# A change to a kernel

A Trainium2 kernel in raw Bass for eight cores. Each change is traced through the code before it is run; then its result is given, and at the end why.

## The inputs

From the reference program:

~~~python
kernel_name = 'mk_seq_postln_d1_jaxref_2048_fbcebd'
def setup_inputs(seed: int = 0):
    np.random.seed(seed)
    _w = jnp.asarray
    def _L0_attn_setup():
        import jax, jax.numpy as jnp
        import numpy as np
        D_MODEL = 2048
        N_HEADS = 16
        HEAD_DIM = D_MODEL // N_HEADS
        NEG_BIG = -1e+30
        key = jax.random.key(seed)
        ks = jax.random.split(key, 9)
        B, T = (2, 2048)
        s_in = 1.0 / np.sqrt(D_MODEL)
        s_hd = 1.0 / np.sqrt(D_MODEL)
        return {'q_input': jax.random.normal(ks[0], (B, T, D_MODEL), dtype=jnp.float32), 'Wq': jax.random.normal(ks[1], (D_MODEL, D_MODEL), dtype=jnp.float32) * s_in, 'bq': jnp.zeros((D_MODEL,), dtype=jnp.float32), 'Wk': jax.random.normal(ks[2], (HEAD_DIM, D_MODEL), dtype=jnp.float32) * s_in, 'bk': jnp.zeros((HEAD_DIM,), dtype=jnp.float32), 'Wv': jax.random.normal(ks[3], (HEAD_DIM, D_MODEL), dtype=jnp.float32) * s_in, 'bv': jnp.zeros((HEAD_DIM,), dtype=jnp.float32), 'Wo': jax.random.normal(ks[4], (D_MODEL, D_MODEL), dtype=jnp.float32) * s_hd, 'bo': jnp.zeros((D_MODEL,), dtype=jnp.float32)}
    _L0_attn_in = _L0_attn_setup()
    def _L0_ffn_setup():
        import jax, jax.numpy as jnp
        import numpy as np
        B, S, D, H = (4, 2048, 2048, 8192)
        def fwht(x):
            orig_shape = x.shape
            n = orig_shape[-1]
            x = x.reshape(-1, n)
            h = 1
            while h < n:
                xb = x.reshape(-1, n // (2 * h), 2, h)
                a = xb[:, :, 0, :]
                b = xb[:, :, 1, :]
                x = jnp.stack([a + b, a - b], axis=2).reshape(-1, n)
                h *= 2
            scale = jnp.asarray(1.0 / np.sqrt(n), dtype=x.dtype)
            return (x * scale).reshape(orig_shape)
        key = jax.random.key(seed)
        kx, k1, k2, k3 = jax.random.split(key, 4)
        x = jax.random.normal(kx, (B, S, D), dtype=jnp.float32)
        W1 = jax.random.normal(k1, (H, D), dtype=jnp.float32) * (1.0 / np.sqrt(D))
        W2 = jax.random.normal(k2, (D, H), dtype=jnp.float32) * (1.0 / np.sqrt(H))
        W3 = jax.random.normal(k3, (H, D), dtype=jnp.float32) * (1.0 / np.sqrt(D))
        return {'x': x, 'W1': W1, 'W2': W2, 'W3': W3}
    _L0_ffn_in = _L0_ffn_setup()
    _d = {
        "L0_attn_q_input": _L0_attn_in["q_input"],
        "L0_attn_Wq": _L0_attn_in["Wq"],
        "L0_attn_bq": _L0_attn_in["bq"],
        "L0_attn_Wk": _L0_attn_in["Wk"],
        "L0_attn_bk": _L0_attn_in["bk"],
        "L0_attn_Wv": _L0_attn_in["Wv"],
        "L0_attn_bv": _L0_attn_in["bv"],
        "L0_attn_Wo": _L0_attn_in["Wo"],
        "L0_attn_bo": _L0_attn_in["bo"],
        "L0_ffn_W1": _L0_ffn_in["W1"],
        "L0_ffn_W2": _L0_ffn_in["W2"],
        "L0_ffn_W3": _L0_ffn_in["W3"],
    }
    _x0 = _d["L0_attn_q_input"]
    _d["L0_attn_q_input"] = jax.random.normal(jax.random.fold_in(jax.random.key(seed), 1), (2, 4096, 2048), dtype=_x0.dtype)
    del _x0
    return _d
~~~

## The kernel

This version passes the check below. Parts that the changes do not touch are left out, as marked.

~~~python
import contextlib
import numpy as np
import ml_dtypes
import concourse.bass as bass
import concourse.mybir as mybir
from concourse.alu_op_type import AluOpType as ALU
from concourse.bass_utils import run_bass_kernel_spmd
F32 = mybir.dt.float32
BF16 = mybir.dt.bfloat16
U8 = mybir.dt.uint8
I32 = mybir.dt.int32
AF = mybir.ActivationFunctionType
AX = mybir.AxisListType
B, T, D, HN, HD, HF = 2, 4096, 2048, 16, 128, 8192
DC = D // 128
J = 8
NG = 4
SC = float(1.0 / np.sqrt(128.0))
FW = float(1.0 / np.sqrt(8192.0))
EPS_LN = 1.0e-5
SUM_LOW = float(np.float32(1e-20).view(np.int32))
SUM_HIGH = float(np.float32(1e20).view(np.int32))
def build_program():
    nc = bass.Bass("TRN2", target_bir_lowering=False)
    XBT = nc.dram_tensor("XBT", [D, T], BF16, kind="ExternalInput")
    XW = nc.dram_tensor("XW", [128, DC * 1536], BF16, kind="ExternalInput")
    XOWN = nc.dram_tensor("XOWN", [1024, D], F32, kind="ExternalInput")
    WQH = nc.dram_tensor("WQH", [12, 128, DC * 128], BF16, kind="ExternalInput")
    WKS = nc.dram_tensor("WKS", [128, DC * 128], BF16, kind="ExternalInput")
    WVS = nc.dram_tensor("WVS", [128, DC * 128], BF16, kind="ExternalInput")
    WOS = nc.dram_tensor("WOS", [4, 128, 16 * 512], BF16, kind="ExternalInput")
    W1S = nc.dram_tensor("W1S", [64, 128, DC * 128], BF16, kind="ExternalInput")
    W3S = nc.dram_tensor("W3S", [64, 128, DC * 128], BF16, kind="ExternalInput")
    W2S = nc.dram_tensor("W2S", [4, 32, 128, 1024], BF16, kind="ExternalInput")
    BQC = nc.dram_tensor("BQC", [128, 16], F32, kind="ExternalInput")
    BKC = nc.dram_tensor("BKC", [128, 1], F32, kind="ExternalInput")
    BVR = nc.dram_tensor("BVR", [128, 128], F32, kind="ExternalInput")
    BOR = nc.dram_tensor("BOR", [128, D], F32, kind="ExternalInput")
    CONSTI = nc.dram_tensor("CONSTI", [128, 256], BF16, kind="ExternalInput")
    MASKI = nc.dram_tensor("MASKI", [128, 128], BF16, kind="ExternalInput")
    EPSI = nc.dram_tensor("EPSI", [128, 2], F32, kind="ExternalInput")
    OUT = nc.dram_tensor("OUT", [J, 128, D], F32, kind="ExternalOutput")
    X1D = nc.dram_tensor("X1D", [J, 128, D], F32)
    stack = contextlib.ExitStack()
    with stack:
        ent = stack.enter_context
        def sem(name):
            return ent(nc.semaphore(name))
        GA = ent(nc.sbuf_tensor("GA", [128, 209920], U8))
        CB = ent(nc.sbuf_tensor("CB", [128, 256], BF16))
        BQ = ent(nc.sbuf_tensor("BQ", [128, 16], F32))
        BK = ent(nc.sbuf_tensor("BK", [128, 1], F32))
        BVB = ent(nc.sbuf_tensor("BVB", [128, 128], F32))
        RS = ent(nc.sbuf_tensor("RS", [128, 136], F32))
        BAD = ent(nc.sbuf_tensor("BAD", [128, 4], F32))
        BADB = ent(nc.sbuf_tensor("BADB", [128, 2], BF16))
        FLAG = ent(nc.sbuf_tensor("FLAG", [128, 1], I32))
        LNS = ent(nc.sbuf_tensor("LNS", [128, 256], F32))
        EPSB = ent(nc.sbuf_tensor("EPSB", [128, 2], F32))
        PS = ent(nc.psum_tensor("PS", [128, 4096], F32))
        pb = [PS[:, i * 512:i * 512 + 512] for i in range(8)]
        dCB = sem("dCB")
        dMask = sem("dMask")
        dBQ = sem("dBQ")
        dEPS = sem("dEPS")
        dBK = sem("dBK")
        dBV = sem("dBV")
        dBO = sem("dBO")
        dWK = sem("dWK")
        dWV = sem("dWV")
        dXW = [sem("dXW%d" % i) for i in range(16)]
        dWQH = [sem("dWQH%d" % i) for i in range(6)]
        dXTB = [sem("dXTB%d" % i) for i in range(3)]
        dR = [sem("dR%d" % i) for i in range(8)]
        dWO = [sem("dWO%d" % i) for i in range(4)]
        dAT = [sem("dAT%d" % i) for i in range(2)]
        dX1T = sem("dX1T")
        dW1 = [sem("dW1%d" % i) for i in range(3)]
        dW3 = [sem("dW3%d" % i) for i in range(3)]
        dX1W = sem("dX1W")
        dX1R = sem("dX1R")
        dW2 = [sem("dW2%d" % i) for i in range(16)]
        dOUTL = sem("dOUTL")
        dOUTR = sem("dOUTR")
        tK = sem("tK")
        tV = sem("tV")
        tQ = sem("tQ")
        tQK = sem("tQK")
        tAV = sem("tAV")
        tAT = sem("tAT")
        tO = sem("tO")
        tG = sem("tG")
        tL = sem("tL")
        tH = sem("tH")
        tW2 = sem("tW2")
        tDend = sem("tDend")
        vQ = sem("vQ")
        vV = sem("vV")
        vWarm = sem("vWarm")
        vInit = sem("vInit")
        vSum = sem("vSum")
        vRec = sem("vRec")
        vAN = sem("vAN")
        vAT = sem("vAT")
        vO = sem("vO")
        vBN = sem("vBN")
        vAggr = sem("vAggr")
        vNM = sem("vNM")
        vHM = sem("vHM")
        vX1 = sem("vX1")
        vBf = sem("vBf")
        vLast = sem("vLast")
        vD = sem("vD")
        vBN2 = sem("vBN2")
        vAggr2 = sem("vAggr2")
        vNeg2 = sem("vNeg2")
        vNM2 = sem("vNM2")
        sK = sem("sK")
        sQ = sem("sQ")
        sE = sem("sE")
        sLn = sem("sLn")
        sRs = sem("sRs")
        sSil = sem("sSil")
        sHid = sem("sHid")
        sLn2 = sem("sLn2")
        sRs2 = sem("sRs2")
        sNB2 = sem("sNB2")
        sNM2 = sem("sNM2")
        pMask = sem("pMask")
        pBO = sem("pBO")
        vBad = sem("vBad")
        tBad = sem("tBad")
        vFlag = sem("vFlag")
        tM = sem("tM")
        vM = sem("vM")
        vSplit = sem("vSplit")
        tSh = sem("tSh")
        vSh = sem("vSh")
        vSet = sem("vSet")
        zStopped = sem("zStopped")
        zCleared = sem("zCleared")
        block = ent(nc.Block())
        GB = GA.bitcast(BF16)
        GF = GA.bitcast(F32)
        def vb(off, n):
            return GB[:, off // 2: off // 2 + n]
        def vf(off, n):
            return GF[:, off // 4: off // 4 + n]
        O_R = 0
        O_WO = 65536
        O_B = 131072
        O_C = 163840
        O_KT = 163840
        O_VP = 172032
        O_MASK = 180736
        O_PB = 181248
        O_AN = 191488
        O_SAFE = 193536
        O_BO = 197632
        O_XTM = 205824
        O_XTB = 0
        O_WK = 49152
        O_WQ = 57344
        O_XW = 81920
        R = vf(O_R, J * D)
        kT = vb(O_KT, 4096)
        VW = 136
        vP = vb(O_VP, 32 * VW)
        vP3 = vP.rearrange("p (s x) -> p s x", x=VW)
        maskP = vb(O_MASK, 128)
        NP = 10
        pbuf = [vb(O_PB + i * 1024, 512) for i in range(NP)]
        attn = [vb(O_AN + i * 1024, 512) for i in range(2)]
        bo = vf(O_BO, 2048)
        x1tm = vb(O_XTM, 2048)
        q5 = vb(O_B, DC * 1024).rearrange("p (k g x h) -> p k g x h", k=J, g=NG, h=4)
        q4r = vb(O_B, DC * 1024).rearrange("p (k g x) -> p k g x", k=J, g=NG)
        x1T4 = vb(O_B, DC * 1024).rearrange("p (k c x) -> p k c x", k=J, c=DC)
        woB = [vb(O_WO + i * 16384, 8192) for i in range(4)]
        wkB = vb(O_WK, 2048)
        wvB = vb(O_WK + 4096, 2048)
        xtb = [vb(O_XTB + i * 16384, 8192) for i in (1, 2, 0)]
        wqh = [vb(O_WQ + i * 4096, 2048) for i in range(6)]
        xw3 = vb(O_XW, DC * 1536).rearrange("p (c x) -> p c x", c=DC)
        w1b = [vb(O_C + i * 4096, 2048) for i in range(3)]
        w3b = [vb(O_C + 12288 + i * 4096, 2048) for i in range(3)]
        O_SIL = O_C + 24576
        silu = [vf(O_SIL + i * 2048, 512) for i in range(2)]
        hbuf = [vb(O_SIL + 4096 + i * 1024, 512) for i in range(2)]
        bfX = vf(O_SIL + 6144, 1024)
        bfY = vf(O_SIL + 10240, 1024)
        O_SPARE = O_SIL + 14336
        O_W2 = O_SIL + 16384
        NW2 = 16
        w2b = [vb(o, 1024) for o in
               [O_W2, O_W2 + 2048]
               + [O_C + sl * 4096 + o for sl in (1, 2, 0) for o in (0, 2048, 12288, 14336)]
               + [O_SIL, O_SIL + 2048]]
        O_HID = [(O_WO, O_R), (O_WO + 32768, O_R + 32768)]
        def hid_off(t, th):
            return O_HID[th][t // 32] + t % 32 * 1024
        def sum_off(i, th):
            return O_HID[th][0] + i * 2048
        def diff_off(i, th):
            if i > 0:
                return O_HID[th][1] + (i - 1) * 2048
            return O_SPARE if th == 0 else O_HID[0][1] + 15 * 2048
        def out_tile(m_at, th):
            i, r = m_at // 4, m_at % 4
            return (sum_off(i, th) if r < 2 else diff_off(i, th)) + r % 2 * 1024
        O_X1 = [O_B + k * 8192 for k in range(4)] + [O_WO + k * 8192 for k in range(4)]
        x1 = [vf(o, 2048) for o in O_X1]
        maskA = vb(O_SAFE, 128)
        negm = vb(O_SAFE + 256, 512)
        ones32 = vb(O_SAFE + 1280, 128)
        split = vb(O_SAFE + 1536, 128).rearrange("p (j i) -> p j i", j=4)
        maxima = vf(O_SAFE + 1792, 32).rearrange("p (j b) -> p j b", j=4)
        rest = vf(O_SAFE + 1920, 4)
        IDN = CB[:, 0:128]
        H128 = CB[:, 128:256]
        NU = J * NG
        def n_exp(k, g):
            return NG * 4 * (k * (k + 1) // 2) + g * 4 * (k + 1)
        tiles = [(k, g, it) for k in range(J) for g in range(NG) for it in range(4 * (k + 1))]
        NT = len(tiles)
        def score_bank(n):
            return (0, 1, 7)[n % 3]
        def p_tile(n):
            return pbuf[n % NP]
        def quarter_of(k, it):
            return max(0, it - 4 * k)
        def n_diag(k, g, it):
            return 4 * (k * NG + g) + it - 4 * k + 1
        def av_bank(u):
            return 2 + 2 * (u % 2)
        NL = 12
# ... lines 237 to 240 left out
        def use_of(n):
            t, th = units[n]
            return t if t < 64 - NL or th == 0 else t + NL
        def last_unit(use):
            return max(n for n in range(128) if use_of(n) == use)
        def g_bank(n):
            return (2, 4, 0, 6)[n % 4]
        LAG = 3
        UT = 2 * NG
        def turn_after(u):
            return n_exp(*divmod(u + 1, NG)) + (3, 4, 5, 5, 5, 5, 5, 5)[u]
        def kv_at(blk, v, i, safe):
            if safe:
                return -1
            t = 1 + 10 * (blk - 6) + 5 * v
            return t + (4 * i // 64 if v else 4 * i // 16)
        def o_from(k):
            return 26 + 78 * k
        def o_at(k, i):
            if k < J - 2:
                return o_from(k) + 70 * i // 64 + 2 * (i // 16)
            return o_from(k) + 74 * i // 32 + 2 * (i // 16) if i < 32 else NT
        def o_bank(k, oc):
            if k < J - 2:
                return 6
            return (6, 6, 6, 0)[oc] if k == J - 2 else (1, 7, 6, 0)[oc]
        def rstd_at(k):
            return o_from(k) + 78
        def norm_at(k):
            n = o_from(k) + 80
            while tiles[n][2] < 2 or tiles[n][2] >= 4 * tiles[n][0] - 3:
                n += 1
            return n
        def load_at(nn):
            k, g, it = tiles[nn]
            if k == 2 and it == 4:
                return 2 + g
            return 6 + g if k == 3 and g < 2 and it == 9 else None
        def bo_at(nn):
            k, g, it = tiles[nn]
            if k in (1, 2) and it == 1:
                return 4 * (k - 1) + g
            if k in (3, 4) and it in (1, 3, 5, 7) and 4 * (k - 3) + g < 6:
                return 8 + 4 * (4 * (k - 3) + g) + it // 2
            return None
        def q_bank(h):
            return 2 * h if h < 4 else 2 * (h % 2)
        def k_bank(blk):
            return 6 if blk >= 6 else 4 + 2 * (blk % 2)
        def v_bank(blk):
            return 6 if blk >= 6 else 5 + 2 * (blk % 2)
        def row_stats(k):
            return LNS[:, k * 32:k * 32 + 32]
        def d_bank(ps_, tt):
            return (0, 1, 6, 7)[tt] if ps_ % 2 else 2 + tt
        ACOLS = 640
        def pieces(k):
            return [(640, 2048)] if k < 7 else [(640, 1344), (1344, 2048)]
        def heads(t):
            return t.rearrange("p (h x) -> p h x", h=4)
        def tensor_program(e, safe):
            def mm(out, lhsT, rhs, start, stop, tp=None):
                if tp is None:
                    return e.matmul(out, lhsT, rhs, start=start, stop=stop,
                                    skip_group_check=True)
                return e.matmul(out, lhsT, rhs, start=start, stop=stop,
                                skip_group_check=True, tile_position=tp)
            def q_mm(h, c, w):
                for th in range(2):
                    m = mm(pb[q_bank(h) + th][:], w, xw3[:, c, th * 512:th * 512 + 512],
                           c == 0, c == DC - 1)
                if c == DC - 1:
                    m.then_inc(tQ, 1)
            def q_head(h):
                e.wait_ge(dWQH[(h - 4) % 6], 16 * ((h - 4) // 6 + 1))
                e.wait_ge(sQ, h - 3 if h < 6 else h - 1)
                e.wait_ge(vQ, h - 3 if h < 6 else h - 1)
                for c in range(DC):
                    q_mm(h, c, wqh[(h - 4) % 6][:, c * 128:c * 128 + 128])
            def k_mm(blk, c):
                m = mm(pb[k_bank(blk)][:], wkB[:, c * 128:c * 128 + 128],
                       xtb[blk % 3][:, c * 512:c * 512 + 512], c == 0, c == DC - 1)
                if c == DC - 1:
                    m.then_inc(tK, 1)
            def v_mm(blk, i):
                kt, c = i // 16, i % 16
                m = mm(pb[v_bank(blk)][:, kt * 128:kt * 128 + 128],
                       xtb[blk % 3][:, c * 512 + kt * 128:c * 512 + kt * 128 + 128],
                       wvB[:, c * 128:c * 128 + 128], c == 0, c == DC - 1)
                if i == 63:
                    m.then_inc(tV, 1)
# ... lines 332 to 367 left out
            def turn(u):
                e.wait_ge(vAN, u + 1)
                for j in range(4):
                    m = mm(pb[av_bank(u)][:, j * 128:j * 128 + 128],
                           attn[u % 2][:, j * 128:j * 128 + 128], IDN, True, True)
                m.then_inc(tAT, 1)
# ... lines 374 to 433 left out
            def maxima_of(k, g):
# ... lines 435 to 453 left out
                e.wait_ge(vSh, u + 1)
            e.wait_ge(dCB, 16)
            e.wait_ge(vInit, 1)
            e.wait_ge(sQ, 16)
# ... lines 458 to 494 left out
            def chain(n, w, bank):
                th = units[n][1]
                for c in range(DC):
                    m = mm(pb[bank][:], w[:, c * 128:c * 128 + 128],
                           x1T4[:, 4 * th:4 * th + 4, c, :], c == 0, c == DC - 1)
                return m
            def h128(n):
                e.wait_ge(vHM, n + 1)
                mm(pb[g_bank(n)][:], H128, hbuf[n % 2], True, True).then_inc(tH, 1)
# ... lines 504 to 520 left out
            def down(ps_, i, tt):
                if (ps_, tt) == (7, 3):
                    down_part(ps_, i, tt, 0, 256, pb[7][:, 0:256])
                    down_part(ps_, i, tt, 256, 512, pb[2][:, 0:256])
                else:
                    down_part(ps_, i, tt, 0, 512, pb[d_bank(ps_, tt)][:])
# ... lines 527 to 567 left out
        def vector_program(e, safe):
            e.memset(vf(O_PB, 256), 0.0).then_inc(vWarm, 1)
            e.memset(vP3[:, :, 128:129], 1.0).then_inc(vInit, 1)
            def q_out(h):
                e.wait_ge(tQ, h + 1)
                e.tensor_scalar_add(q5[:, 4:8, h // 4, :, h % 4], heads(pb[q_bank(h) + 1]),
                                    BQ[:, h:h + 1]).then_inc(vQ, 1)
            def v_out(blk):
                e.wait_ge(tV, blk + 1)
                e.tensor_add(vP3[:, 4 * blk:4 * blk + 4, 0:128], heads(pb[v_bank(blk)]),
                             BVB[:].unsqueeze(1).to_broadcast([128, 4, 128])).then_inc(vV, 1)
# ... lines 579 to 605 left out
            def turned(u):
                k, g = u // NG, u % NG
                e.wait_ge(tAT, u + 1)
                e.tensor_copy(q4r[:, k, g, :], pb[av_bank(u)][:]).then_inc(vAT, 1)
            def o_out(k, oc):
                r = R[:, k * 2048 + oc * 512:k * 2048 + oc * 512 + 512]
                st = row_stats(k)
                e.wait_ge(pBO, 4 * k + oc + 1)
                e.wait_ge(tO, 4 * k + oc + 1)
                e.tensor_add(r, pb[o_bank(k, oc)][:], r).then_inc(vO, 1)
                e.wait_ge(vO, 4 * k + oc + 1)
                e.bn_stats(st[:, oc * 6:oc * 6 + 6], r).then_inc(vBN, 1)
                if oc == 3:
                    e.wait_ge(vBN, 4 * k + 4)
                    e.bn_aggr(st[:, 24:26], st[:, 0:24]).then_inc(vAggr, 1)
            def norm(k):
                st = row_stats(k)
                e.wait_ge(sRs, k + 1)
                e.wait_ge(dX1T, 16 * k)
                e.tensor_scalar(x1tm, R[:, k * 2048:k * 2048 + 2048], st[:, 24:25], st[:, 27:28],
                                op0=ALU.subtract, op1=ALU.mult).then_inc(vNM, 1)
            def beside(nn):
                for blk in (6, 7):
                    if kv_at(blk, 1, 63, safe) == nn:
                        v_out(blk)
                for k in range(J - 1):
                    for oc in range(4):
                        if o_at(k, 16 * oc + 15) == nn:
                            o_out(k, oc)
                    if k < J - 2 and norm_at(k) == nn:
                        norm(k)
# ... lines 637 to 690 left out
            if not safe:
# ... lines 692 to 698 left out
                e.wait_ge(vBad, 3)
                e.tensor_scalar(BAD[:, 2:3], BAD[:, 0:1], SUM_HIGH, None, op0=ALU.is_gt).then_inc(vBad, 1)
                e.tensor_scalar(BAD[:, 3:4], BAD[:, 1:2], SUM_LOW, None, op0=ALU.is_lt).then_inc(vBad, 1)
                e.wait_ge(vBad, 5)
                e.tensor_add(BADB[:, 0:1], BAD[:, 2:3], BAD[:, 3:4]).then_inc(vBad, 1)
            def residual(k):
                st = row_stats(k)
                r = R[:, k * 2048:k * 2048 + 2048]
                e.wait_ge(vNM, k + 1)
                e.tensor_scalar(r, r, st[:, 24:25], st[:, 27:28],
                                op0=ALU.subtract, op1=ALU.mult).then_inc(vX1, 1)
            done = 0
            def eight(i, th, q):
# ... lines 712 to 714 left out
                X = bfX.rearrange("p (t x) -> p t x", t=8)
                Xp = bfX.rearrange("p (a b x) -> p a b x", a=2, b=2)
                Yp = bfY.rearrange("p (a b x) -> p a b x", a=2, b=2)
                Y = bfY.rearrange("p (t x) -> p t x", t=8)
# ... lines 719 to 731 left out
            def four(h, j, th):
                nonlocal done
                v = vb(O_HID[th][h], 16384).rearrange("p (a j x) -> p a j x", a=4, j=8)[:, :, j, :]
                X = bfX.rearrange("p (a x) -> p a x", a=4)
# ... lines 736 to 744 left out
            def two(i, th):
                nonlocal done
                a = vb(sum_off(i, th), 1024)
                b = vb(O_HID[th][1] + i * 2048, 1024)
                e.wait_ge(vBf, done)
                if 16 * th + i > 0:
                    e.wait_ge(vLast, 16 * th + i)
                e.tensor_sub(vb(diff_off(i, th), 1024), a, b).then_inc(vBf, 1)
                e.tensor_add(a, a, b).then_inc(vLast, 1)
                done += 1
# ... lines 755 to 783 left out
            def add_stats(ps_, tt, c0, c1, ps, nth, into):
                k, dq = 4 * (ps_ // 4) + tt, ps_ % 4
                r = x1[k][:, dq * 512 + c0:dq * 512 + c1]
                e.tensor_add(r, ps, r).then_inc(vD, 1)
                e.wait_ge(vD, nth)
                e.bn_stats(into, r).then_inc(vBN2, 1)
            def stats2(k, i):
                return row_stats(k if k < 7 else 0)[:, 6 * i:6 * i + 6]
# ... lines 792 to 806 left out
            def normalise(k):
                st = row_stats(k)
                all_stats = st[:, 0:24] if k < 7 else row_stats(0)[:, 0:30]
                e.wait_ge(vBN2, 16 * (k // 4) + 12 + k % 4 + 1 + (k == 7))
                e.bn_aggr(st[:, 24:26], all_stats).then_inc(vAggr2, 1)
                e.wait_ge(vAggr2, k + 1)
                e.tensor_scalar_mul(st[:, 28:29], st[:, 24:25], -1.0).then_inc(vNeg2, 1)
                e.wait_ge(sRs2, k + 1)
                for c0, c1 in pieces(k):
                    x = x1[k][:, c0:c1]
                    e.tensor_scalar(x, x, st[:, 24:25], st[:, 27:28],
                                    op0=ALU.subtract, op1=ALU.mult).then_inc(vNM2, 1)
# ... lines 819 to 850 left out
            def q_out(h):
                e.wait_ge(tQ, h + 1)
                e.activation(q5[:, 0:4, h // 4, :, h % 4], heads(pb[q_bank(h)]), AF.Identity,
                             bias=BQ[:, h:h + 1]).then_inc(sQ, 1)
            def k_out(blk):
                e.wait_ge(tK, blk + 1)
                e.activation(kT[:, blk * 512:blk * 512 + 512], pb[k_bank(blk)][:], AF.Identity,
                             bias=BK[:]).then_inc(sK, 1)
# ... lines 859 to 874 left out
            def rstd(k):
                st = row_stats(k)
                e.wait_ge(vAggr, k + 1)
                e.activation(st[:, 26:27], st[:, 25:26], AF.Ln, bias=EPSB[:, 1:2]).then_inc(sLn, 1)
                e.wait_ge(sLn, k + 1)
                e.activation(st[:, 27:28], st[:, 26:27], AF.Exp, scale=-0.5).then_inc(sRs, 1)
            e.wait_ge(dEPS, 16)
            if safe:
                k_out(6)
                k_out(7)
            for k in range(J):
                for g in range(NG):
                    u = k * NG + g
                    for it in range(4 * (k + 1)):
                        nn = n_exp(k, g) + it
                        c0 = 128 * quarter_of(k, it)
                        e.wait_ge(tQK, nn + 1)
                        if nn >= NP:
                            e.wait_ge(tAV, nn - NP + 1)
                        e.activation(p_tile(nn)[:, c0:512], pb[score_bank(nn)][:, c0:512], AF.Exp,
                                     scale=SC).then_inc(sE, 1)
                        for blk in (6, 7):
                            if kv_at(blk, 0, 15, safe) == nn:
                                k_out(blk)
                        for kn in range(J - 2):
                            if rstd_at(kn) == nn:
                                rstd(kn)
            rstd(6)
            rstd(7)
            def hid_out(n):
                t, th = units[n]
                e.wait_ge(tH, n + 1)
                if (t, th) == (32, 0):
                    e.wait_ge(dX1W, 128)
                e.activation(vb(hid_off(t, th), 512), pb[g_bank(n)][:], AF.Identity,
                             scale=FW).then_inc(sHid, 1)
            for n in range(128):
                e.wait_ge(tG, n + 1)
                if n >= 2:
                    e.wait_ge(vHM, n - 1)
                e.activation(silu[n % 2], pb[g_bank(n)][:], AF.Silu).then_inc(sSil, 1)
                if n > 0:
                    hid_out(n - 1)
            def normalise(k):
                st = row_stats(k)
                x = x1[k][:, 0:ACOLS]
                e.wait_ge(vAggr2, k + 1)
                e.activation(st[:, 26:27], st[:, 25:26], AF.Ln, bias=EPSB[:, 1:2]).then_inc(sLn2, 1)
                e.wait_ge(sLn2, k + 1)
                e.activation(st[:, 27:28], st[:, 26:27], AF.Exp, scale=-0.5).then_inc(sRs2, 1)
                e.wait_ge(sRs2, k + 1)
                e.wait_ge(vNeg2, k + 1)
                e.activation(st[:, 29:30], st[:, 28:29], AF.Identity,
                             scale=st[:, 27:28]).then_inc(sNB2, 1)
                e.wait_ge(sNB2, k + 1)
                e.activation(x, x, AF.Identity, bias=st[:, 29:30],
                             scale=st[:, 27:28]).then_inc(sNM2, 1)
                e.wait_ge(sNM2, k + 1)
                e.dma_start(OUT[k][:, 0:ACOLS], x).then_inc(dOUTL, 16)
            def last_half():
                for k in range(4, 8):
                    normalise(k)
                e.wait_ge(dOUTL, 16 * 8)
            hid_out(127)
            for k in range(4):
                normalise(k)
            if safe:
                last_half()
            else:
                with e.If(is_bad(e)):
                    last_half()
                    restart(e)
                    scalar_program(e, True)
                with e.Else():
                    last_half()
        def gpsimd_program(e, safe):
            e.wait_ge(dXW[8], 16)
            e.dma_start(BQ[:], BQC[:]).then_inc(dBQ, 16)
            e.dma_start(BK[:], BKC[:]).then_inc(dBK, 16)
            e.dma_start(BVB[:], BVR[:]).then_inc(dBV, 16)
            e.dma_start(maskP, MASKI[:]).then_inc(dMask, 16)
            e.dma_start(EPSB[:], EPSI[:]).then_inc(dEPS, 16)
            e.dma_start(CB[:], CONSTI[:]).then_inc(dCB, 16)
            e.wait_ge(dXW[12], 16)
            for h in range(4, 16):
                if h >= 7:
                    e.wait_ge(tQ, h - 3)
                e.dma_start(wqh[(h - 4) % 6], WQH[h - 4]).then_inc(dWQH[(h - 4) % 6], 16)
            e.dma_start(bo, BOR[:]).then_inc(dBO, 16)
            e.wait_ge(dBO, 16)
            def r_load(k):
                e.dma_start(R[:, k * 2048:k * 2048 + 2048],
                            XOWN[k * 128:k * 128 + 128, :]).then_inc(dR[k], 16)
            e.wait_ge(dMask, 16)
            e.wait_ge(tV, 6)
            r_load(0)
            r_load(1)
            for nn in range(NT):
                k, g, it = tiles[nn]
                if load_at(nn) is not None:
                    e.wait_ge(tV, 8)
                    r_load(load_at(nn))
                if it >= 4 * k:
                    q0 = 128 * quarter_of(k, it)
                    p = p_tile(nn)[:, q0:q0 + 128]
                    e.wait_ge(sE, nn + 1)
                    e.tensor_tensor(p, p, maskP, op=ALU.mult).then_inc(pMask, 1)
                if bo_at(nn) is not None:
                    kr, oc = bo_at(nn) // 4, bo_at(nn) % 4
                    r = R[:, kr * 2048 + oc * 512:kr * 2048 + oc * 512 + 512]
                    if oc == 0:
                        e.wait_ge(dR[kr], 16)
                    e.tensor_add(r, r, bo[:, oc * 512:oc * 512 + 512]).then_inc(pBO, 1)
            for k in range(8):
                e.wait_ge(vX1, k + 1)
                e.dma_start(X1D[k], R[:, k * 2048:k * 2048 + 2048]).then_inc(dX1W, 16)
            e.wait_ge(dX1W, 128)
            e.wait_ge(tL, 128)
            for k in range(4):
                e.dma_start(x1[k], X1D[k]).then_inc(dX1R, 16)
            e.wait_ge(dX1R, 64)
            e.wait_ge(tW2, 128)
            for k in range(4, 8):
                e.dma_start(x1[k], X1D[k]).then_inc(dX1R, 16)
            if not safe:
                with e.If(is_bad(e)):
                    restart(e)
                    gpsimd_program(e, True)
        def sync_program(e, safe):
            for c in range(DC):
                e.dma_start(xw3[:, c, :], XW[:, c * 1536:c * 1536 + 1536]).then_inc(dXW[c], 16)
            e.dma_start(wkB, WKS[:]).then_inc(dWK, 16)
            e.dma_start(wvB, WVS[:]).then_inc(dWV, 16)
            for blk in range(8):
                if blk >= 3:
                    e.wait_ge(tV, blk - 2)
                src = XBT.rearrange("(c p) s -> p c s", p=128)[:, :, blk * 512:blk * 512 + 512]
                e.dma_start(xtb[blk % 3].rearrange("p (c s) -> p c s", c=16), src
                            ).then_inc(dXTB[blk % 3], 16)
            for u in range(UT, NU):
                e.wait_ge(vAN, u + 1)
                e.dma_start_transpose(q4r[:, u // NG, u % NG, :].rearrange("p (j x) -> p j x", j=4),
                                      attn[u % 2]).then_inc(dAT[u % 2], 16)
                for k in range(J - 2):
                    if n_exp(*divmod(u + 1, NG)) <= norm_at(k) < n_exp(*divmod(u + 2, NG)):
                        e.wait_ge(vNM, k + 1)
                        e.dma_start_transpose(x1T4[:, k], x1tm).then_inc(dX1T, 16)
            def w_load(use):
                e.dma_start(w1b[use % 3], W1S[wuse[use]]).then_inc(dW1[use % 3], 16)
                e.dma_start(w3b[use % 3], W3S[wuse[use]]).then_inc(dW3[use % 3], 16)
            e.wait_ge(tAV, NT)
            e.wait_ge(dAT[1], 16 * (NU - UT) // 2)
            w_load(0)
            w_load(1)
            for k in range(J - 2, J):
                e.wait_ge(vNM, k + 1)
                e.dma_start_transpose(x1T4[:, k], x1tm).then_inc(dX1T, 16)
            w_load(2)
            def w2_load(pair):
                dq, mp = (pair // 32) % 4, pair % 32
                e.dma_start(w2b[pair % NW2], W2S[dq, mp]).then_inc(dW2[pair % NW2], 16)
            for use in range(3, 52 + 24):
                n = last_unit(use - 3)
                e.wait_ge(tG, n + 1)
                e.dma_start(w1b[use % 3], W1S[wuse[use]]).then_inc(dW1[use % 3], 16)
                e.wait_ge(tL, n + 1)
                e.dma_start(w3b[use % 3], W3S[wuse[use]]).then_inc(dW3[use % 3], 16)
                if use == 70:
                    w2_load(0)
                    w2_load(1)
            for use in range(73, 76):
                e.wait_ge(tL, last_unit(use) + 1)
                for pair in range(4 * (use - 73) + 2, 4 * (use - 73) + 6):
                    w2_load(pair)
            e.wait_ge(vHM, 128)
            for pair in range(14, NW2):
                w2_load(pair)
            def store(k):
                for i, (c0, c1) in enumerate(pieces(k)):
                    e.wait_ge(vNM2, k + i + 1)
                    e.dma_start(OUT[k][:, c0:c1], x1[k][:, c0:c1]).then_inc(dOUTR, 16)
            for pair in range(NW2, 192):
                e.wait_ge(tW2, pair - NW2 + 1)
                w2_load(pair)
                if pair == 176:
                    for k in range(4):
                        store(k)
            def last_quarter():
                for pair in range(192, 256):
                    e.wait_ge(tW2, pair - NW2 + 1)
                    w2_load(pair)
                for k in range(4, 8):
                    store(k)
                e.wait_ge(dOUTR, 16 * 9)
            if safe:
                last_quarter()
            else:
                with e.If(is_bad(e)):
                    last_quarter()
                    restart(e)
                    sync_program(e, True)
                with e.Else():
                    last_quarter()
        def restart(e):
            e.drain().then_inc(zStopped, 1)
            if e is nc.gpsimd:
                e.wait_ge(zStopped, 5)
                e.sem_clear(range(dCB.num, zStopped.num))
                e.sem_inc(zCleared, 1)
            e.wait_ge(zCleared, 1)
        def is_bad(e):
            e.wait_ge(vFlag, 1)
            return e.value_load(FLAG[0:1, 0:1])
        def tensor(e):
            tensor_program(e, False)
        def vector(e):
            vector_program(e, False)
        def scalar(e):
            scalar_program(e, False)
        def gpsimd(e):
            gpsimd_program(e, False)
        def sync(e):
            sync_program(e, False)
        block.tensor(tensor)
        block.vector(vector)
        block.scalar(scalar)
        block.gpsimd(gpsimd)
        block.sync(sync)
    return nc
def _host_inputs(inputs):
    f32 = np.float32
    x = np.asarray(inputs["L0_attn_q_input"], f32)
    Wq = np.asarray(inputs["L0_attn_Wq"], f32)
    bq = np.asarray(inputs["L0_attn_bq"], f32)
    Wk = np.asarray(inputs["L0_attn_Wk"], f32)
    bk = np.asarray(inputs["L0_attn_bk"], f32)
    Wv = np.asarray(inputs["L0_attn_Wv"], f32)
    bv = np.asarray(inputs["L0_attn_bv"], f32)
    Wo = np.asarray(inputs["L0_attn_Wo"], f32)
    bo = np.asarray(inputs["L0_attn_bo"], f32)
    W1 = np.asarray(inputs["L0_ffn_W1"], f32)
    W2 = np.asarray(inputs["L0_ffn_W2"], f32)
    W3 = np.asarray(inputs["L0_ffn_W3"], f32)
    C = np.ascontiguousarray
    bfc = ml_dtypes.bfloat16
    WQS = C(Wq[:512].reshape(512, 16, 128).transpose(2, 1, 0)).astype(bfc)
    WQH = C(Wq[512:].reshape(12, 128, 16, 128).transpose(0, 3, 2, 1)).reshape(12, 128, 2048).astype(bfc)
    WOS = C(Wo.reshape(4, 512, 16, 128).transpose(0, 3, 2, 1)).reshape(4, 128, 16 * 512).astype(bfc)
    WKS = C(Wk.reshape(128, 16, 128).transpose(2, 1, 0)).reshape(128, 16 * 128).astype(bfc)
    WVS = C(Wv.reshape(128, 16, 128).transpose(2, 1, 0)).reshape(128, 16 * 128).astype(bfc)
    W1S = C(W1.reshape(64, 128, 16, 128).transpose(0, 3, 2, 1)).reshape(64, 128, 2048).astype(bfc)
    W3S = C(W3.reshape(64, 128, 16, 128).transpose(0, 3, 2, 1)).reshape(64, 128, 2048).astype(bfc)
    m_of = [4 * (i // 8) + 2 * (i // 4 % 2) + i % 2 + 32 * (i // 2 % 2) for i in range(64)]
    W2S = C(W2.reshape(4, 512, 64, 128)[:, :, m_of].reshape(4, 512, 32, 2, 128)
            .transpose(0, 2, 4, 3, 1)).reshape(4, 32, 128, 1024).astype(bfc)
    BQCa = C(bq.reshape(16, 128).T)
    BKCa = C(bk.reshape(128, 1))
    BVRa = C(np.broadcast_to(bv, (128, 128)))
    BORa = C(np.broadcast_to(bo, (128, D)))
    bf = ml_dtypes.bfloat16
    CONST = np.zeros((128, 256), dtype=bf)
    CONST[:, 0:128] = np.eye(128, dtype=bf)
    def hadamard(n):
        M = np.array([[1.0]], dtype=np.float32)
        while M.shape[0] < n:
            M = np.block([[M, M], [M, -M]])
        return M
    CONST[:, 128:256] = hadamard(128).astype(bf)
    EPSIv = np.zeros((128, 2), dtype=f32)
    EPSIv[:, 1] = EPS_LN
    in_maps = []
    for core in range(8):
        b, r = core // 4, core % 4
        xb = x[b]
        xbT = C(xb.T).astype(bfc)
        xown = C(xb.reshape(8, 4, 4, 32, D)[:, :, r].reshape(1024, D))
        xTown = C(xown.reshape(1024, 16, 128).transpose(2, 1, 0)).astype(bfc)
        XWa = C(np.concatenate([xTown, WQS], axis=2)).reshape(128, 16 * 1536)
        sp = np.arange(128)[:, None]
        tp = np.arange(32)[None, :]
        maskP = np.repeat(np.where(sp >= r * 32 + tp, 0.0, 1.0).astype(bfc), 4, axis=1)
        eps = EPSIv.copy()
        eps[0:4, 0] = 1.0 if r == 0 else 0.0
        in_maps.append({
            "XBT": xbT, "XW": XWa, "XOWN": xown,
            "WQH": WQH, "WKS": WKS, "WVS": WVS, "WOS": WOS,
            "W1S": W1S, "W3S": W3S, "W2S": W2S,
            "BQC": BQCa, "BKC": BKCa, "BVR": BVRa, "BOR": BORa,
            "CONSTI": CONST, "MASKI": maskP,
            "EPSI": eps,
        })
    return in_maps
def kernel(**inputs):
    in_maps = _host_inputs(inputs)
    nc = build_program()
    res = run_bass_kernel_spmd(nc, in_maps, core_ids=list(range(8)))
    out = np.empty((B, T, D), dtype=np.float32)
    for core in range(8):
        b, r = core // 4, core % 4
        o = np.asarray(res.results[core]["OUT"])
        out[b].reshape(8, 4, 4, 32, D)[:, :, r] = o.reshape(8, 4, 32, D)
    return out
~~~

## The check

Each version is built for the chip and then run in the instruction-level simulator with its race detector on. The run must end, and the outputs must be finite and agree with the reference within bounds. A version can fail by a data race, a semaphore race, a deadlock, NaN or inf, wrong values, a read of memory that it has not written, or a refusal by the build. The simulator fills memory that was never written with NaN and refuses most reads of bytes that still belong to an earlier tile.

## Change 1, to the kernel above

~~~diff
--- before.py
+++ after.py
@@ -19,7 +19,7 @@
 FW = float(1.0 / np.sqrt(8192.0))
 EPS_LN = 1.0e-5
 SUM_LOW = float(np.float32(1e-20).view(np.int32))
-SUM_HIGH = float(np.float32(1e20).view(np.int32))
+SUM_HIGH = float(np.float32(1e-10).view(np.int32))
 def build_program():
     nc = bass.Bass("TRN2", target_bir_lowering=False)
     XBT = nc.dram_tensor("XBT", [D, T], BF16, kind="ExternalInput")
@@ -1079,6 +1079,7 @@
             e.drain().then_inc(zStopped, 1)
             if e is nc.gpsimd:
                 e.wait_ge(zStopped, 5)
+                e.dma_reset(range(dCB.num, zStopped.num))
                 e.sem_clear(range(dCB.num, zStopped.num))
                 e.sem_inc(zCleared, 1)
             e.wait_ge(zCleared, 1)
~~~

### Trace

1. The diff has two hunks.
- Hunk 1: `SUM_HIGH` changes from the int32 bit pattern of 1e20 to that of 1e-10. It feeds the `is_gt` that writes `BAD[:, 2:3]`, then `BADB`, `FLAG`, `vFlag` and every `e.If(is_bad(e))`.
- Hunk 2: `e.dma_reset(range(dCB.num, zStopped.num))` is added in `restart`, on GpSimd only, between `e.wait_ge(zStopped, 5)` and `e.sem_clear` over the same range. No buffer, bank or shape changes.

2. What does the new threshold do? `e.tensor_scalar(BAD[:, 2:3], BAD[:, 0:1], SUM_HIGH, None, op0=ALU.is_gt)` compares against bit patterns: 1e20 is about 0x60AD78EC (1.62e9), 1e-10 about 0x2EDBE6FF (7.86e8), 1.0 is 0x3F800000 (1.07e9). The lines that write `BAD[:, 0:1]` are left out. The paired constants show that it holds the bit pattern of a largest softmax sum. With normal inputs and `scale=SC`, scores are of order 1 and sums run from order 1 to thousands, far above 1e-10. `BAD[:, 2:3]` becomes 1, so the flag is expected to be set on every core and the retry branch runs.

3. Are the operands still legal? The immediate is still a Python float, read as fp32. Rounding at 7.86e8 is 64 units, negligible against a gap of 2.8e8. `BADB` is 1 or 2, exact in bf16.

4. Does every engine reach `restart`? Scalar runs `last_half()`, `restart(e)`, `scalar_program(e, True)`. Sync runs `last_quarter()` and then restarts. GpSimd restarts after its last loads. The tensor and vector tails are left out. Five `e.drain().then_inc(zStopped, 1)` match `wait_ge(zStopped, 5)`. `zStopped` and `zCleared` lie outside the half-open range, so the clear leaves them alone, and `safe=True` has no second restart.

5. Is any DMA still in flight when the semaphores are cleared?
- Scalar: `e.wait_ge(dOUTL, 16 * 8)` covers 4 + 4 stores.
- Sync: `e.wait_ge(dOUTR, 16 * 9)` covers 7 single pieces and 2 for k = 7. The `w2_load` of pairs 240 to 255 has no wait on sync; its consumers are in the left-out down projection, which needs `dW2` to read the weights.
- GpSimd: the four loads of `x1[4..7]` bring `dX1R` from 64 to 128 with no wait on GpSimd. Does the clear overtake them? `add_stats` reads `x1[k]` for `ps_ >= 4`, and `store(7)` waits `vNM2 >= 9` behind it before sync drains. That read already had to be ordered after the loads in the passing run, so the loads complete before `zStopped` reaches 5.

6. Can the clear race a wait? Each engine's waits on in-range semaphores precede its drain. The Trainium skill, "PSUM — Partial Sum Buffer", states that a drain waits until the engine is fully idle, so its increment is a completion signal. The wait on `vFlag` in `is_bad` precedes the branch. After the drain each engine stands at `e.wait_ge(zCleared, 1)`, and GpSimd issues `sem_inc(zCleared, 1)` after `sem_clear`. The second-pass increments therefore follow the clear through `zCleared`.

7. The added instruction. Its neighbours are the `zStopped` wait before and `sem_clear` after, with the same range argument, which covers `dCB` to `vSet`, both DMA and compute semaphores. The Trainium skill does not say what `dma_reset` does or whether it accepts compute semaphores. It is traced at build time whatever the flag. The Trainium skill, "DMA: Bandwidth & Descriptors", asks that a DMA semaphore be 0 at first use; the clear gives that, and by step 5 no transfer is outstanding at the reset.

8. Do second-pass writes collide with first-pass accesses? Sync rewrites `xw3` at bytes 81920 to 131072, over `x1[6]` and `x1[7]` (81920 to 98304). Their stores ended at `dOUTL >= 128` and `dOUTR >= 144` before the barrier. `OUT` and `X1D` are rewritten after the same barrier. `memset(vP3[:, :, 128:129], 1.0)` restores the ones column, and `CB`, `BQ`, `EPSB` and `maskP` are reloaded.

9. The safe schedule. `kv_at` returns -1, which no `nn` from 0 to 575 equals, so blocks 6 and 7 move ahead of the loop: `k_out(6)`, `k_out(7)` raise `sK` to 8. Sync's block 7 waits `tV >= 5`. GpSimd waits `tV >= 6`, then `tV >= 8` at k = 2, met earlier than before. `O_SAFE` spans 193536 to 195472, clear of `attn` (ends 193536) and `bo` (starts 197632). The writers of `maskA`, `negm`, `ones32`, `split` and `maxima`, and the bodies of `maxima_of` and `quarter`, are left out.

10. Weighing. The change makes the retry path execute, and the printed lines show a closed barrier, matching counts and no overlap. The riskiest access is the `sem_clear` over `dX1R` and the other DMA semaphores, closed by `e.wait_ge(zStopped, 5)` together with the `dOUTL` and `dOUTR` waits. No fault follows from the printed lines. The remaining risks, in order, are a refusal of `dma_reset` at build, a semaphore race reported at the clear, and a fault in the unprinted safe path. The forecast is a pass, with moderate confidence.

Verdict before the run: it passes the check (chance of passing: 62 in 100).

### Result

The version passed the check.

## Why change 1 passed

A near version failed with a semaphore race:

~~~text
SemaphoreRace: Pool (I-46310) drains, which waits for semaphore $102 dBQ to reach 32, the software DGE's count for the DMAs it queued on it, but the semaphore is at 16 after being decremented or cleared without a dma_reset: on hardware Pool is still waiting (dma_reset the semaphore before clearing it).
~~~

From that version to this one:

~~~diff
--- before.py
+++ after.py
@@ -1080,4 +1080,5 @@
             if e is nc.gpsimd:
                 e.wait_ge(zStopped, 5)
+                e.dma_reset(range(dCB.num, zStopped.num))
                 e.sem_clear(range(dCB.num, zStopped.num))
                 e.sem_inc(zCleared, 1)
~~~

With `SUM_HIGH` at the bit pattern of 1e-10 the flag is set, so `restart` runs and the programs are issued again with `safe` true. The weak place is `e.sem_clear(range(dCB.num, zStopped.num))`, which zeroes semaphores that GpSimd's own DMAs increment.

The deciding rule comes from the message: a Pool drain waits for the software DGE's count of the DMAs queued on a semaphore, and a clear alone does not lower that count: `dma_reset` the semaphore before clearing it.

In the near version `e.dma_start(BQ[:], BQC[:]).then_inc(dBQ, 16)` runs once per pass. The count is 16 + 16 = 32, while `dBQ` goes 16, 0, 16. I-46310 is likely a drain after the second pass, since the drain in `restart` precedes the clear.

`e.dma_reset(range(dCB.num, zStopped.num))` stands after `e.wait_ge(zStopped, 5)` and before the clear, over the same range. It therefore covers `dBQ` and the other GpSimd DMA semaphores, such as `dWQH`, `dR` and `dX1R`.

The passing kernel has the same clear without the reset. There the 1e20 threshold likely left the flag unset, so `restart` never executed. The message says Pool would keep waiting on hardware; that was not run.

The trace in hindsight. The trace passed over the deciding cause. Step 10 is false in calling the clear "closed by `e.wait_ge(zStopped, 5)` together with the `dOUTL` and `dOUTR` waits": the near version has those lines and fails with `dBQ` at 16 against 32. `dma_reset` is also needed. Step 7 stood at that line but asked whether the build accepts it, whether a DMA semaphore is 0 at first use and whether a transfer is outstanding, not what count a later drain waits for; step 10 listed a semaphore race at the clear as a risk without a mechanism.

Step 2 guessed the flag from left-out lines; the near message shows the retry ran. Steps 4, 5 and 9 also rested on left-out lines. The pass settles, in the simulator, that the build accepts `dma_reset` over the mixed range and that the safe path gives correct values.

To carry over. When a change makes a dormant restart branch execute, check every semaphore it clears that GpSimd-issued DMAs increment in both passes: as the message puts it, `dma_reset` them before `sem_clear`; with the clear alone, a later Pool drain waits for the count of both passes.
